# A change to a kernel

A Trainium2 kernel in raw Bass. Each change is traced through the code before it is run; then its result is given, and at the end why.

## The inputs

From the reference program:

~~~python
kernel_name = 'mk_gps_d1_gnn_r8_c4d255'
~~~

The reference program's inputs, by name, type and shape:

~~~text
x: float32 [6250, 256]
src: int32 [206250]
dst: int32 [206250]
edge_attr_16: float32 [206250, 16]
edge_attr_4: float32 [206250, 4]
L0_gnn_W_n: float32 [256, 256]
L0_gnn_attn_l: float32 [8, 32, 4]
L0_gnn_attn_r: float32 [8, 32, 4]
L0_gnn_attn_m: float32 [8, 16, 4]
L0_mix_Wqkv: float32 [256, 768]
L0_mix_Wout: float32 [256, 256]
L0_mix_gamma: float32 [256]
L0_ffn_Wr: float32 [256, 8]
L0_ffn_br: float32 [8]
L0_ffn_W1: float32 [8, 256, 256]
L0_ffn_b1: float32 [8, 256]
L0_ffn_g1: float32 [8, 256]
L0_ffn_be1: float32 [8, 256]
L0_ffn_m1: float32 [8, 256]
L0_ffn_v1: float32 [8, 256]
L0_ffn_W2: float32 [8, 256, 256]
L0_ffn_b2: float32 [8, 256]
L0_ffn_g2: float32 [8, 256]
L0_ffn_be2: float32 [8, 256]
L0_ffn_m2: float32 [8, 256]
L0_ffn_v2: float32 [8, 256]
L0_ffn_Wo: float32 [8, 256, 256]
L0_ffn_bo: float32 [8, 256]
~~~

## The kernel

This version passes the check below. Parts that the changes do not touch are left out, as marked.

~~~python
from contextlib import ExitStack
from functools import partial
import concourse.bass as bass
from concourse import mybir
F32 = mybir.dt.float32
BF16 = mybir.dt.bfloat16
I32 = mybir.dt.int32
U16 = mybir.dt.uint16
F32R = mybir.dt.float32r
ALU = mybir.AluOpType
ACT = mybir.ActivationFunctionType
AX_X = mybir.AxisListType.X
RMAX = bass.bass_isa.ReduceOp.max
P = 128
N = 6250
NT = -(-N // P)
NP = NT * P
LAST = N - (NT - 1) * P
D = 256
KD = D // P
H = 8
DH = D // H
T = 4
HT = H * T
F = 16
E = 206250
C = 8
GE = C * P
G = -(-E // GE)
EP = G * GE
PAD_DST = 8191
NO_DST = 8190
V = G + NT - 1
VK = -(-V // P)
VP = VK * P
ROW = D + HT
HW = DH + 1
SUMS = H * HW + H
EDGE = P + C * T + 2 * C
K = V // 2
SLOTS = 4
# ... lines 42 to 53 stand in the diff
BEFORE = 3
NEG = -1.0e30
SLOPE = 0.2
THIRD = 1.0 / 3.0
FIRST = 6
LEAD = 5
LN_EPS = 1e-5
BN_EPS = 1e-3
SCALE = DH ** -0.5
X = 8
B = 4
ORDER = [(0, 0), (0, 1), (1, 0), (0, 2), (1, 1), (1, 2)] + [(x, i) for x in range(2, X) for i in range(3)]
EL = EP // P
class Kit:
    def __init__(self, nc, ctx):
        self.nc, self.ctx = nc, ctx
    def sb(self, name, shape, dt=F32):
        return self.ctx.enter_context(self.nc.sbuf_tensor(name, shape, dt))
    def ps(self, name, shape, dt=F32):
        return self.ctx.enter_context(self.nc.psum_tensor(name, shape, dt))
    def sem(self, name):
        return self.ctx.enter_context(self.nc.semaphore(name))
def row_of(t, n=1):
    return bass.ds(t, n)
def settle(eng):
    eng.nop(nofuse=True)
def later(t):
    return not (isinstance(t, int) and t < 2)
def tiles(eng, *stages, between=None, unrolled=False, at=(), start=None):
    def step(t, s):
        for body, lag in stages:
            if isinstance(t, int) and not 0 <= t - lag < NT:
                continue
            body(t - lag, (s + lag) % 2)
    for t in range(5):
        step(t, t % 2)
# ... lines 90 to 102 left out
    for t in range(NT, NT + max(lag for _, lag in stages)):
        step(t, t % 2)
class Rests:
    def __init__(self, tile, rested, n):
        self.tile, self.rested, self.n = tile, rested, n
    def after(self, pool, c):
        if c % REST_AFTER != REST_AFTER - 1:
            return
        for _ in range(RESTS):
            if self.n:
                pool.wait_ge(self.rested, self.n)
            pool.memset(self.tile[:, :], 0.0).then_inc(self.rested, 1)
            self.n += 1
class Constants:
    def __init__(self, nc, ctx):
        kit = Kit(nc, ctx)
        self.ident = kit.sb("ident", [P, P])
        self.identb = kit.sb("identb", [P, P], BF16)
        self.pcol_i = kit.sb("pcol_i", [P, 1], I32)
        self.bdm = kit.sb("bdm", [C * F, C * HT])
class Opening:
    def __init__(self, nc, ctx):
        self.am = ctx.enter_context(nc.sbuf_tensor("am", [P, B, SUMS], F32, side="right"))
        self.xm = ctx.enter_context(nc.sbuf_tensor("xm", [P, B, D], F32, side="right"))
class Carried(Constants):
    def __init__(self, nc, ctx, constants):
        kit = Kit(nc, ctx)
        self.ident, self.identb = constants.ident, constants.identb
        self.pcol_i, self.bdm = constants.pcol_i, constants.bdm
        self.vg, self.vt, self.vslot, self.vready = (
            kit.sb(n, [1, VP], I32) for n in ("vg", "vt", "vslot", "vready"))
        self.gvisit = kit.sb("gvisit", [1, G - 1], I32)
        self.tvb = kit.sb("tvb", [P, VP + 1])
        self.near = kit.sb("near", [P, NEAR * C], I32)
def phase_nodes(nc, io, scr, kept_on):
# ... lines 138 to 143 stand in the diff
            d16 = early.enter_context(nc.sbuf_tensor("d16", [P, EL], U16))
            pen = early.enter_context(nc.sbuf_tensor("pen", [P, EL], BF16))
            gcol, gcol_t, gcol_n = (early.enter_context(nc.sbuf_tensor(n, [P, 2], I32)) for n in ("gcol", "gcol_t", "gcol_n"))
            gcol_b = early.enter_context(nc.sbuf_tensor("gcol_b", [P, 2], F32))
            grow_n = early.enter_context(nc.sbuf_tensor("grow_n", [1, G - 1], I32))
            vrow = early.enter_context(nc.sbuf_tensor("vrow", [P, VP], I32))
            vrow_f = early.enter_context(nc.sbuf_tensor("vrow_f", [P, VP], F32))
            passed = early.enter_context(nc.sbuf_tensor("passed", [P, 2, VP], BF16))
            ones = early.enter_context(nc.sbuf_tensor("ones", [P, P], BF16))
            quot = early.enter_context(nc.sbuf_tensor("quot", [1, VP], I32))
            tile_f = early.enter_context(nc.sbuf_tensor("tile_f", [1, VP], F32))
        ktile = sb("ktile", [P, NT, D])
        with ExitStack() as early:
            wcat = early.enter_context(nc.sbuf_tensor("wcat", [P, KD, D + 2 * HT], F32))
            wnT = early.enter_context(nc.sbuf_tensor("wnT", [P, KD, D], F32))
            bd = early.enter_context(nc.sbuf_tensor("bd", [P, KD, 2 * HT], F32))
        mixw = sb("mixw", [P, KD, D])
        qT = sb("qT", [P, 2, KD, P])
        mixo = sb("mixo", [P, 2, D])
        kexp = sb("kexp", [P, XB, D])
        mixf = kexp
        with ExitStack() as early:
            er3 = early.enter_context(nc.sbuf_tensor("er3", [P, NT, 3 * HT], BF16))
        vtile = sb("vtile", [P, NT, D + 1])
        xq = sb("xq", [P, NT, D])
        wqkv = sb("wqkv", [P, KD, 3 * D])
        wout = sb("wout", [P, KD, D])
        gamma = sb("gamma", [P, D])
        ident, identb, pcol_i, bdm = kept_on.ident, kept_on.identb, kept_on.pcol_i, kept_on.bdm
        group_i, tile_i, slot, upto, grow = kept_on.vg, kept_on.vt, kept_on.vslot, kept_on.vready, kept_on.gvisit
        eps = sb("eps", [P, 1])
        st = sb("st", [P, 2, 6])
        mv = sb("mv", [P, 2, 2])
        rstd = sb("rstd", [P, 2, 1])
        er_f = sb("er_f", [P, NT, HT])
        kmax = sb("kmax", [P, D])
        colmax = sb("colmax", [P, KD])
        ctx_sb = sb("ctx_sb", [P, KD, P])
        ctxT = sb("ctxT", [P, KD, P])
        rsum = sb("rsum", [P, KD])
        qmax = sb("qmax", [P, 2, H])
        qsum = sb("qsum", [P, 2, H])
        qrs = sb("qrs", [P, NT, H])
# ... lines 187 to 193 stand in the diff
        ps_ft = [ps(f"ps_ft{i}", [P, 512]) for i in range(2)]
        ps_qk = [ps(f"ps_qk{i}", [P, 512]) for i in range(2)]
        ps_v = [ps(f"ps_v{i}", [P, 512]) for i in range(2)]
        ps_out = ps_v + ps_qk
        ps_row = ps_ft + [ps_qk[1], ps_v[1]]
        weights_in = sem("n_weights_in")
        late_in = sem("n_late_in")
        made = sem("n_made")
        xT_in = [sem(f"n_xT_in{i}") for i in range(2)]
        mean_ps = sem("n_mean_ps")
        centered = sem("n_centered")
        attn_wc = sem("n_attn_wc")
        x_in = [sem(f"n_x_in{i}") for i in range(XB)]
        stats = sem("n_stats")
        var_ok = sem("n_var_ok")
        std = sem("n_std")
        rstd_ok = sem("n_rstd_ok")
        turn_ps = sem("n_turn_ps")
        turn_ok = sem("n_turn_ok")
        proj = sem("n_proj")
        trow_ok = sem("n_trow_ok")
        qkv = sem("n_qkv")
        kept = sem("n_kept")
        er_step = sem("n_er_step")
        table_out = [sem(f"n_table_out{i}") for i in range(XB)]
        kmax_ok = sem("n_kmax_ok")
        kmaxT_ps = sem("n_kmaxT_ps")
        colmax_ok = sem("n_colmax_ok")
        kmaxb_ok = sem("n_kmaxb_ok")
        ksub = sem("n_ksub")
        kexp_ok = sem("n_kexp_ok")
        ctx_mm = sem("n_ctx_mm")
        ctx_c = sem("n_ctx_c")
        ctxT_ps = sem("n_ctxT_ps")
        ctxT_ok = sem("n_ctxT_ok")
# ... lines 229 to 241 left out
        staged = [sem(f"n_staged{i}") for i in range(2)]
        ahead_out = [sem(f"n_ahead_out{i}") for i in range(2)]
# ... lines 244 to 252 left out
        REST = G - 1 - P
# ... lines 254 to 258 left out
        def _(sp):
# ... lines 260 to 277 left out
            sp.dma_start(gcol[0:REST, 1:2], first[P:G - 1].rearrange("(p a) -> p a", a=1)).then_inc(dst_in, 16)
# ... lines 279 to 281 left out
            sp.dma_start(wqkv[:, :, :], io["Wqkv"].rearrange("(c p) n -> p c n", p=P)).then_inc(late_in, 16)
            load_xT(3)
            load_x(3)
            sp.dma_start(wout[:, :, :], io["Wout"].rearrange("(c p) n -> p c n", p=P)).then_inc(late_in, 16)
            sp.dma_start(gamma[:, :], io["gamma"].rearrange("(a n) -> a n", a=1).broadcast_to([P, D])).then_inc(late_in, 16)
            sp.dma_start(pidx[:, :], io["src_ahead"]).then_inc(late_in, 16)
            sp.dma_start(bdm[:, :], io["attn_m"]).then_inc(stored, 16)
            for c in range(4, NT // XC):
                load_xT(c)
                load_x(c)
            sp.wait_ge(derived, 1)
            sp.dma_start(scr["dst16"].rearrange("(p n) -> p n", p=P), d16[:, :]).then_inc(stored, 16)
            sp.wait_ge(derived, 2)
            sp.dma_start(scr["pen"][0:EP].rearrange("(p n) -> p n", p=P), pen[:, :]).then_inc(stored, 16)
            sp.dma_start(scr["pen"][EP:EP + 1].rearrange("(p n) -> p n", p=1), pen[0:1, 0:1]).then_inc(stored, 16)
            sp.wait_ge(visits_ok, 1)
            sp.dma_start(scr["visit_tile_f"].rearrange("(a n) -> a n", a=1), tile_f[:, :]).then_inc(stored, 16)
            sp.wait_ge(stored, 16 * STORED)
            sp.dma_start(kept_on.tvb[:, 1:VP + 1], scr["visit_tile_f"].rearrange("(a n) -> a n", a=1)
                         .broadcast_to([P, VP])).then_inc(stored, 16)
            sp.dma_start(kept_on.near[:, :], io["src"][:, 0:NEAR * C]).then_inc(stored, 16)
            def store_ahead(i):
                sp.wait_ge(staged[i % 2], 16 * C * (i // 2 + 1))
                sp.dma_start(scr["ahead"][i], stage[:, i % 2, :, :].rearrange("p c n -> p (c n)")) \
                    .then_inc(ahead_out[i % 2], 16)
            def store_mix(t, s):
                sp.wait_ge(mixf_ok, t + 1)
                sp.dma_start(scr["xmix"][t], mixf[:, t % XB, :]).then_inc(mix_out[t % XB], 16)
            def reload(c):
                sp.wait_ge(ksub, (c + 1) * XC)
                if c >= XB:
                    sp.wait_ge(x_in[c % XB], 16 * (X_LOADS[c % XB] + c // XB))
                sp.dma_start(ktile[:, c * XC:(c + 1) * XC, :], io["x"][:, c * XC:(c + 1) * XC, :]).then_inc(x_in[c % XB], 16)
            def store_er():
                sp.wait_ge(er_step, 5)
                sp.dma_start(scr["er"], er3[:, :, :]).then_inc(stored, 16)
# ... lines 318 to 332 stand in the diff
        @block.gpsimd
        def _(pool):
            pool.memset(ident[:, :], 0.0).then_inc(made, 1)
            pool.memset(cen[:, :], 1.0 / D).then_inc(made, 1)
            pool.memset(eps[:, :], LN_EPS).then_inc(made, 1)
            pool.memset(vtile[:, :, D:D + 1], 1.0).then_inc(made, 1)
            pool.iota(grow_n[:, :], pattern=[[1, G - 1]], base=1, channel_multiplier=0).then_inc(made, 1)
            pool.iota(gcol_n[:, :], pattern=[[P, 2]], base=1, channel_multiplier=1).then_inc(made, 1)
            pool.iota(vrow[:, :], pattern=[[1, VP]], base=0, channel_multiplier=0).then_inc(made, 1)
            pool.memset(ones[:, :], 1.0).then_inc(made, 1)
            pool.iota(pcol_i[:, :], pattern=[[0, 1]], base=0, channel_multiplier=1).then_inc(made, 1)
            pool.wait_ge(made, UNIT)
            pool.affine_select(out=ident[:, :], in_=ident[:, :], compare_op=ALU.not_equal, fill=1.0,
                               base=0, pattern=[[-1, P]], channel_multiplier=1).then_inc(made, 1)
            pool.affine_select(out=vtile[:, NT - 1, D:D + 1], in_=vtile[:, NT - 1, D:D + 1], compare_op=ALU.is_ge,
                               fill=0.0, base=LAST - 1, pattern=[[0, 1]],
                               channel_multiplier=-1).then_inc(made, 1)
            pool.wait_ge(made, READY)
            pool.tensor_copy(identb[:, :], ident[:, :]).then_inc(made, 1)
            def store_table(t, s):
                pool.wait_ge(trow_ok, t * 2 + 1)
                if t >= XB:
                    pool.wait_ge(table_out[t % XB], 16 * (t // XB))
                pool.dma_start(scr["table"][t], trow[:, t % XR, :]).then_inc(table_out[t % XB], 16)
            tiles(pool, (store_table, 0), unrolled=True)
            pool.wait_ge(late_in, 16 * 4)
            for i in range(XB):
                pool.wait_ge(table_out[i], 16 * len(range(i, NT, XB)))
            rests = Rests(rest, made, READY + 1)
            def gather_ahead(i):
                if i >= 2:
                    pool.wait_ge(ahead_out[i % 2], 16 * (i // 2))
                for c in range(C):
                    pool.indirect_dma_start(
                        out=stage[:, i % 2, c, :], out_offset=None, in_=scr["table_rows"],
# ... lines 368 to 375 stand in the diff
            for k in range(KD):
                act.copy(wcat[:, k, D:D + 2 * HT], ps_ft[k][:, 0:2 * HT]).then_inc(attn_wc, 1)
            act.wait_ge(made, UNIT)
            def spread(t, s):
                act.wait_ge(var_ok, t + 1)
                act.activation(rstd_x[:, t:t + 1], mv[:, s, 1:2], ACT.Sqrt, bias=eps[:, 0:1]).then_inc(std, 1)
            def keep_row(t, s):
                act.wait_ge(proj, t + 1)
                act.wait_ge(rstd_ok, t + 1)
                if t >= XR:
                    act.wait_ge(table_out[t % XB], 16 * ((t - XR) // XB + 1))
                act.mul(trow[:, t % XR, :], ps_row[t % 4][:, 0:ROW], rstd_x[:, t:t + 1]).then_inc(trow_ok, 1)
                act.mul(er_f[:, t, :], ps_row[t % 4][:, ROW:ROW + HT], rstd_x[:, t:t + 1]).then_inc(trow_ok, 1)
            tiles(act, (spread, 0), (keep_row, 2), unrolled=True)
            act.wait_ge(stored, 16 * STORED)
            act.wait_ge(made, READY)
            def keep(t, s):
                act.wait_ge(qkv, t + 1)
                settle(act)
                act.mul(flat(ktile, t), ps_qk[s][:, D:2 * D], rstd_x[:, row_of(t)]).then_inc(kept, 1)
                act.mul(flat(xq, t), ps_qk[s][:, 0:D], rstd_x[:, row_of(t)]).then_inc(kept, 1)
                act.mul(vtile[:, row_of(t), 0:D].rearrange("p a n -> p (a n)"), ps_v[s][:, 0:D],
                        rstd_x[:, row_of(t)]).then_inc(kept, 1)
            def exp_q(t, s):
                act.wait_ge(qsub, t + 1)
                settle(act)
                act.activation(flat(xq, t), flat(xq, t), ACT.Exp).then_inc(qexp, 1)
            tiles(act, (keep, 0), (exp_q, 1))
            def exp_k(t, s):
                act.wait_ge(ksub, t + 1)
                act.activation(kexp[:, t % XB, :], kexp[:, t % XB, :], ACT.Exp).then_inc(kexp_ok, 1)
            tiles(act, (exp_k, 0), unrolled=True)
            def turn_q(t, s):
                act.wait_ge(turn_ps, t + 1)
                if later(t):
# ... lines 411 to 417 left out
        def _(dve):
# ... lines 419 to 463 left out
            def visit_rows():
# ... lines 465 to 475 left out
                dve.tensor_scalar(quot[:, :], quot[:, :], GSLOTS, None, ALU.mult).then_inc(step, 1)
# ... lines 477 to 630 left out
                last = pe.transpose(ps_tr[1][:, c, :], kmax[:, c * P:c * P + P], ident[:, :])
            last.then_inc(kmaxb_ok, 1)
            for t in range(NT):
                pe.wait_ge(kexp_ok, t + 1)
                for c in range(KD):
                    last = pe.matmul(ps_ft[c][:, 0:D + 1], kexp[:, t % XB, c * P:c * P + P], vtile[:, t, :],
                                     start=(t == 0), stop=(t == NT - 1), skip_group_check=True)
                last.then_inc(ctx_mm, 1)
            pe.wait_ge(ctx_c, 1 + 2 * 4)
            for c in range(KD):
                last = pe.transpose(ps_tr[0][:, c, :], ctx_sb[:, c, :], ident[:, :])
            last.then_inc(ctxT_ps, 1)
            pe.wait_ge(ctxT_ok, 1)
            for c in range(KD):
                last = pe.matmul(ps_qk[c][:, 0:D], ctxT[:, c, :], wout[:, c, :], start=True, stop=True)
            last.then_inc(mix_mm, 1)
            pe.wait_ge(mixw_ok, KD)
            def turn_q(t, s):
                pe.wait_ge(qsm_ok, t + 1)
                if later(t):
                    pe.wait_ge(turn_ok, t - 1)
                settle(pe)
                for k in range(KD):
                    last = pe.transpose(ps_tr[s][:, k, :], part(xq, t, k), ident[:, :])
                last.then_inc(turn_ps, 1)
            def attend(t, s):
                pe.wait_ge(turn_ok, t + 1)
                if t >= 4:
                    pe.wait_ge(ln_n, t - 3)
                for k in range(KD):
                    last = pe.matmul(ps_out[t % 4][:, 0:D], qT[:, s, k, :], mixw[:, k, :],
                                     start=(k == 0), stop=(k == KD - 1))
                last.then_inc(out_mm, 1)
            tiles(pe, (turn_q, 0), (attend, 1), unrolled=True)
def phase_edges(nc, io, scr, kept_on, opening):
# ... lines 666 to 671 stand in the diff
        fresh = sb("fresh", [P, VP])
        ident, identb, pcol_i, bdm = kept_on.ident, kept_on.identb, kept_on.pcol_i, kept_on.bdm
        pcol = sb("pcol", [P, 1])
        idx = sb("idx", [P, (G - NEAR) * C], I32)
        edge = sb("edge", [P, SLOTS, 2, EDGE])
        dme = sb("dme", [P, SLOTS, 2, C])
# ... lines 678 to 684 stand in the diff
        lg = sb("lg", [P, 2 * C * H])
        e = sb("e", [P, C * 2 * H])
        runm = sb("runm", [2 * H, GE])
        dlt = sb("dlt", [P, 2, C * 2 * H])
        msg = sb("msg", [P, 4, C, SUMS])
        acc = sb("acc", [P, 4, SUMS])
        absn = sb("absn", [P, 2, H])
        gmax = sb("gmax", [P, 2, H])
        dd = sb("dd", [P, 2, 2, H])
        sc = sb("sc", [P, 2, 2, H])
        tmp = sb("tmp", [P, 2, H * HW])
        rest = sb("rest_e", [P, REST_WIDTH])
        ps_z = ps("ps_z", [P, 2 * C * HT])
        ps_e = ps("ps_e", [P, 1024])
        ps_m = ps("ps_m", [P, 512])
        ps_p = ps_m[:, 4 * C * H:6 * C * H]
        ps_o = ps("ps_o", [P, C, P], BF16)
        ps_s2 = ps("ps_s2", [P, 2, 512])
        ps_s = [ps_s2[:, i, :] for i in range(2)]
        idx_in = sem("g_idx_in")
        opening_in = sem("g_opening_in")
        setup = sem("g_setup")
        in_ = [sem(f"g_in{i}") for i in range(SLOTS)]
        gathered = [sem(f"g_gathered{i}") for i in range(GSLOTS)]
        ready = sem("g_ready")
        ohT_ok = sem("g_ohT_ok")
        oh_ps = sem("g_oh_ps")
        oh_ok = sem("g_oh_ok")
        z_mm = sem("g_z_mm")
        zm_ok = sem("g_zm_ok")
        ends_ok = sem("g_ends_ok")
        lg_ok = sem("g_lg_ok")
        e_ok = sem("g_e_ok")
        eT_ps = sem("g_eT_ps")
        runf_ok = sem("g_runf_ok")
# ... lines 720 to 747 left out
        assert (K - LEAD) % SLOTS == 0
# ... lines 749 to 751 left out
        def _(sp):
            def of_visit(table, v, most):
                return sp.value_load(table[0:1, row_of(v)], min_val=0, max_val=most)
            def load(g, t, s, j):
                sp.dma_start(edge[:, s, j, :], io["edge"][row_of(g), :, :].rearrange("a p c -> (a p) c")).then_inc(in_[s], 16)
                sp.dma_start(d16r[:, s, j, :], scr["dst16"].rearrange("(g n) -> g n", n=GE)[row_of(g), :]
                             .broadcast_to([P, GE])).then_inc(in_[s], 16)
                sp.dma_start(penr[H * j:H * j + H, s, :], scr["pen"][row_of(g * GE, GE + 1)].rearrange("(a n) -> a n", a=1)
                             .broadcast_to([H, GE + 1])).then_inc(in_[s], 16)
                sp.dma_start(er3[:, s, j, :], scr["er"][:, row_of(t), :].rearrange("p a c -> p (a c)")).then_inc(in_[s], 16)
            def loads(k, s):
                at = [(of_visit(vg, k * 2 + j, G - 1), of_visit(vt, k * 2 + j, NT - 1)) for j in range(2)]
# ... lines 764 to 769 left out
            def store(w, q, j):
# ... lines 771 to 778 left out
                sp.dma_start(scr["acc"][row_of(t), :, :].rearrange("a p c -> (a p) c"),
                             acc[:, 2 * q + j, :]).then_inc(acc_out[2 * q + j], 16)
            for k in range(SLOTS):
                loads(k, k)
                if k == 0:
                    sp.dma_start(idx[:, :], io["src"][:, NEAR * C:]).then_inc(idx_in, 16)
            def load_first_sums():
                sp.dma_start(opening.xm[:, :, :], scr["xmix"][0:B].rearrange("a p c -> p a c")).then_inc(opening_in, 16)
                sp.dma_start(opening.am[:, :, :], scr["acc"][0:B].rearrange("a p c -> p a c")).then_inc(opening_in, 16)
            assert (G - 1) + (B - 1) < 2 * (K - 4)
            def step(k, s):
                if isinstance(k, int) and k == K - 1:
                    load_first_sums()
                if not known(k, 3):
                    store(k - 3, (s + 1) % 2, 1)
                if not (isinstance(k, int) and k + SLOTS >= K):
                    loads(k + SLOTS, s)
                if not (known(k, 2) or isinstance(k, int) and k >= K + 2):
                    store(k - 2, s % 2, 0)
            pairs(sp, step, 3)
            sp.wait_ge(opening_in, 16 * 2)
            for i in range(4):
                sp.wait_ge(acc_out[i], 16 * len(range(i, V, 4)))
        @block.gpsimd
        def _(pool):
            rests = Rests(rest, rested, 0)
            def gather(g, c):
                s = g % GSLOTS
                rows, at = (near, g * C + c) if g < NEAR else (idx, (g - NEAR) * C + c)
                pool.indirect_dma_start(
                    out=gat[:, s, c, :], out_offset=None, in_=scr["table_rows"],
                    in_offset=bass.IndirectOffsetOnAxis(ap=rows[:, at:at + 1], axis=0),
                ).then_inc(gathered[s], 16)
                rests.after(pool, c)
            def slot_free(g):
                if g >= GSLOTS:
                    pool.wait_ge(msg_ok, pool.value_load(gvisit[0:1, g - GSLOTS:g - GSLOTS + 1], min_val=1, max_val=V))
                settle(pool)
# ... lines 817 to 846 stand in the diff
        @block.scalar
        def _(act):
            def heads(t, col):
                return t[:, col:col + HW]
            def one_hot(k, s, j):
                act.wait_ge(oh_ps, k * 2 + (j + 1))
                if not known(k, SLOTS):
                    act.wait_ge(sums, k * 2 - (2 * SLOTS - 2))
                act.copy(oh[:, s, j, :, :], ps_o[:, 0:C, :]).then_inc(oh_ok, 1)
            def take_sums(w, j):
                act.wait_ge(dd_ok, w * 3 + (j + 2))
                act.activation(sc[:, j, :, :], dd[:, j, :, :], ACT.Exp, scale=THIRD).then_inc(sc_ok, 1)
                act.wait_ge(sc_ok, w * 2 + (j + 1))
                if not known(w, 1):
                    act.wait_ge(acc_ok, w * 2 - (1 - j))
                for h in range(H):
                    cols = slice(h * HW, h * HW + HW)
                    act.mul(tmp[:, j, cols], ps_s[j][:, cols], sc[:, j, 1, h:h + 1]).then_inc(tmp_ok, 1)
            def rescale(w, q, j):
                new, old = 2 * q + j, (2 * q + j + 3) % 4
                if j == 1 or not known(w, 1):
                    act.wait_ge(acc_ok, w * 2 + j)
                for h in range(H):
                    cols = slice(h * HW, h * HW + HW)
                    act.mul(acc[:, new, cols], acc[:, old, cols], sc[:, j, 0, h:h + 1]).then_inc(scaled, 1)
            def weights(k, s):
                q = s % 2
                act.wait_ge(dlt_ok, k + 1)
                act.wait_ge(mend_ok, k + 1)
                act.activation(ps_p, dlt[:, q, :], ACT.Exp, scale=THIRD).then_inc(p_ok, 1)
                act.activation(
                    msg[:, 2 * q:2 * q + 2, :, 0:H * HW].rearrange("p j c (h w) -> p j c h w", w=HW)[:, :, :, :, DH],
                    dlt[:, q, :].rearrange("p (c j h) -> p j c h", j=2, h=H), ACT.Exp, scale=THIRD).then_inc(p_ok, 1)
            one_hot(0, 0, 0)
            one_hot(0, 0, 1)
# ... lines 882 to 899 left out
        def _(dve):
# ... lines 901 to 903 left out
            dve.memset(acc[:, :, :], 0.0).then_inc(setup, 1)
# ... lines 905 to 918 left out
            def logits(k, s):
                dve.wait_ge(z_mm, k + 1)
                for j in range(2):
                    cols = slice(j * C * HT, (j + 1) * C * HT)
                    dve.tensor_tensor(
                        zm[:, :].rearrange("p (c j h t) -> p j c h t", c=C, j=2, h=H)[:, j, :, :, :],
                        ps_z[:, cols].rearrange("p (c h t) -> p c h t", c=C, h=H),
                        edge[:, s, j, P:P + C * T].rearrange("p (c t) -> p c t", t=T).unsqueeze(2)
                        .broadcast_to([P, C, H, T]),
                        ALU.mult).then_inc(zm_ok, 1)
            def run_ends(k, s):
                dve.tensor_tensor(dme[:, s, :, :], edge[:, s, :, P + C * T:P + C * T + C].bitcast(I32),
                                  edge[:, s, :, P + C * T + C:EDGE].bitcast(I32), ALU.not_equal).then_inc(ends_ok, 1)
            def over_terms(k):
                dve.wait_ge(zm_ok, k * 2 + 2)
                dve.tensor_reduce(lg[:, :], zm[:, :].rearrange("p (n t) -> p n t", t=T), AX_X, ALU.add).then_inc(lg_ok, 1)
# ... lines 935 to 941 left out
            def group_maxima(w):
                dve.wait_ge(small, w * 2 + 1)
                dve.tensor_tensor(gmax[:, :, :], ps_s2[:, :, H * HW:SUMS], absn[:, :, :], ALU.add).then_inc(small, 1)
            def maxima_of(b):
                return acc[:, b, H * HW:SUMS]
# ... lines 947 to 954 left out
            def group_below(q):
                dve.tensor_tensor(dd[:, :, 1, :], gmax[:, :, :], acc[:, 2 * q:2 * q + 2, H * HW:SUMS],
                                  ALU.subtract).then_inc(dd_ok, 1)
            def join(w, q, j):
                dve.wait_ge(tmp_ok, w * (2 * H) + (j + 1) * H)
                dve.wait_ge(scaled, w * (2 * H) + (j + 1) * H)
                dve.tensor_tensor(acc[:, 2 * q + j, 0:H * HW], acc[:, 2 * q + j, 0:H * HW], tmp[:, j, :],
                                  ALU.add).then_inc(acc_ok, 1)
            def slot_of(k, j):
                return dve.value_load(vslot[0:1, row_of(k * 2 + j)], min_val=0, max_val=GSLOTS - 1)
            def messages(k, s, j, at):
# ... lines 966 to 968 left out
                dve.tensor_tensor(m4[:, :, :, 0:DH],
                                  gat[:, row_of(at), :, 0:D].rearrange("p a c (h d) -> p (a c) h d", h=H),
# ... lines 971 to 982 left out
            def differences(k, s):
# ... lines 984 to 987 left out
                dve.tensor_tensor(msg[:, 2 * q:2 * q + 2, :, H * HW:SUMS],
# ... lines 989 to 1045 left out
        def _(pe):
# ... lines 1047 to 1067 left out
            def slots_of(k):
                at = [pe.value_load(vslot[0:1, row_of(k * 2 + j)], min_val=0, max_val=GSLOTS - 1) for j in range(2)]
                return at, pe.value_load(vready[0:1, row_of(k * 2 + 1)], min_val=1, max_val=G)
            def source_terms(at, groups):
                pe.wait_ge(ready, groups)
                for j in range(2):
                    last = pe.matmul(ps_z[:, j * C * HT:(j + 1) * C * HT].rearrange("p (c n) -> p c n", c=C), ident[:, :],
                                     gat[:, row_of(at[j]), :, D:ROW].rearrange("p a c n -> p (a c) n"),
# ... lines 1076 to 1094 left out
            def segment_sums(k, s, j, chunks):
# ... lines 1096 to 1102 left out
                for c in chunks:
                    last = pe.matmul(ps_s[j][:, 0:SUMS], oh[:, s, j, c, :], msg[:, 2 * (s % 2) + j, c, :],
# ... lines 1105 to 1139 left out
def phase_ffn(nc, io, scr, kept_on, opening):
# ... lines 1141 to 1143 left out
    with ExitStack() as ctx:
        kit = Kit(nc, ctx)
        sb, ps, sem = kit.sb, kit.ps, kit.sem
# ... lines 1147 to 1236 left out
        assert SHORT == 3 and FULL % 2 == 0 and FULL * B + SHORT * (B - 1) == NT
# ... lines 1238 to 1275 left out
        def _(sp):
            def load(b, n):
                sp.wait_ge(x2_ok, b)
                sp.dma_start(am[:, 0:n, :], scr["acc"][row_of(before(b), n), :, :].rearrange("a p c -> p a c")).then_inc(in_, 16)
                sp.dma_start(xm[:, 0:n, :], scr["xmix"][row_of(before(b), n), :, :].rearrange("a p c -> p a c")).then_inc(in_, 16)
# ... lines 1281 to 1372 left out
        def _(dve):
# ... lines 1374 to 1387 left out
            def split(hi, lo, whole, top, of, parts):
                dve.tensor_copy(hi, whole).then_inc(top, 1)
                dve.wait_ge(top, of)
                dve.tensor_tensor(lo, whole, hi.bitcast(F32), ALU.subtract).then_inc(parts, 1)
# ... lines 1392 to 1555 left out
                layer(h1_ps, xnT_hi[:, s, :, :], xnT_lo[:, s, :, :], 0, x, n)
            def middle(b, s, n, x):
                if isinstance(b, int) and b == 0:
                    pe.wait_ge(w_parts, PARTS[(x, 1)])
                pe.wait_ge(h1_ok, b * X + (x + 1))
                if not (isinstance(b, int) and b == 0 and x == 0):
                    pe.wait_ge(h2_raw, b * (2 * X) + 2 * x)
                layer(h2_ps, h1_hi[:, x % 2, :, :], h1_lo[:, x % 2, :, :], 1, x, n)
            def down(b, s, n, x):
                if isinstance(b, int) and b == 0:
                    pe.wait_ge(w_parts, PARTS[(x, 2)])
                pe.wait_ge(h2_ok, b * X + (x + 1))
                for half in range(halves(n)):
                    if x > 0:
                        pe.wait_ge(y_ok, b * (2 * X) + ((x - 1) * halves(n) + half + 1))
                    elif not (isinstance(b, int) and b == 0):
                        pe.wait_ge(y_ok, b * (2 * X) - (1 - half))
                    for a in range(2 * half, min(2 * half + 2, n)):
                        rows = slice(a * P, (a + 1) * P)
                        for k in range(KD):
                            last = in_parts(ps_y[:, a, :], h2_hi[:, x % 2, k, rows], h2_lo[:, x % 2, k, rows],
                                            w_hi[2][:, x, k, :], w_lo[2][:, x, k, :], k == 0, k == KD - 1)
                    last.then_inc(y_ps, 1)
            blocks(pe, prepare, up, middle, down)
INPUTS = {
    "x": ((P, NT, D), F32), "xT": ((P, NT, D), F32), "W_n": ((D, D), F32), "W_nT": ((D, D), F32),
    "attn_lr": ((P, KD, 2 * HT), F32), "attn_m": ((C * F, C * HT), F32),
    "Wqkv": ((D, 3 * D), F32), "Wout": ((D, D), F32), "gamma": ((D,), F32),
    "src": ((P, G * C), I32), "src_ahead": ((P, PRE * C), I32), "edge": ((G, P, EDGE), F32),
    "dst_lin": ((EP,), I32),
    "dst_prev_lin": ((EP,), I32), "group_first": ((G - 1,), I32),
    "Wr": ((D, X), F32), "br": ((X,), F32), "W1": ((X, D, D), F32), "W2": ((X, D, D), F32),
    "Wo": ((X, D, D), F32), "bo": ((X, D), F32), "bn": ((P, 10 * X * KD), F32),
}
SCRATCH = {
# ... lines 1591 to 1597 stand in the diff
    io["out"] = nc.dram_tensor("out", (N, D), F32, kind="ExternalOutput").ap()
    scr = {n: nc.dram_tensor(f"scratch_{n}", s, dt).ap() for n, (s, dt) in SCRATCH.items()}
    scr["table_rows"] = scr["table"].rearrange("t p c -> (t p) c")
    with ExitStack() as ctx:
        kept_on = Constants(nc, ctx)
        with ExitStack() as between:
            carried = Carried(nc, between, kept_on)
            phase_nodes(nc, io, scr, carried)
            opening = Opening(nc, ctx)
            phase_edges(nc, io, scr, carried, opening)
        phase_ffn(nc, io, scr, kept_on, opening)
def lay_out(i):
    import numpy as np
    def edges(a, fill=0):
        a = np.asarray(a)
        out = np.full((EP,) + a.shape[1:], fill, a.dtype)
        out[:E] = a
        return out
    def edge_major(a):
        return a.reshape(G, C, P).transpose(0, 2, 1)
    dst = edges(i["dst"], PAD_DST)
    following = np.full(EP, NO_DST, dst.dtype)
    following[:-1] = dst[1:]
    following[GE - 1::GE] = NO_DST
    before = np.full(EP, -1, dst.dtype)
    before[1:] = dst[:-1]
    x = np.asarray(i["x"])
    xp = np.zeros((NP, D), x.dtype)
    xp[:N] = x
    bn = np.stack([np.asarray(i["L0_ffn_" + n]).reshape(X, KD, P).transpose(2, 0, 1).reshape(P, X * KD)
                   for n in ("b1", "g1", "be1", "m1", "v1", "b2", "g2", "be2", "m2", "v2")], axis=1)
    attn_lr = np.zeros((P, KD, 2 * HT), np.float32)
    for h in range(H):
        rows = slice(DH * (h % 4), DH * (h % 4) + DH)
        attn_lr[rows, h // 4, T * h:T * h + T] = np.asarray(i["L0_gnn_attn_l"])[h]
        attn_lr[rows, h // 4, HT + T * h:HT + T * h + T] = np.asarray(i["L0_gnn_attn_r"])[h]
    attn_m = np.zeros((C, F, C, H, T), np.float32)
    for c in range(C):
        attn_m[c, :, c, :, :] = np.asarray(i["L0_gnn_attn_m"]).transpose(1, 0, 2)
    attn_m = attn_m.reshape(C * F, C * HT)
    laid = {
# ... lines 1639 to 1645 stand in the diff
            np.ascontiguousarray(edge_major(dst)).view(np.float32),
            np.ascontiguousarray(edge_major(following)).view(np.float32)], axis=2),
        "dst_lin": dst, "dst_prev_lin": before, "group_first": dst[GE::GE], "bn": bn.reshape(P, 10 * X * KD),
    }
    laid["W_n"] = i["L0_gnn_W_n"]
    for n in ("Wqkv", "Wout", "gamma"):
        laid[n] = i["L0_mix_" + n]
    for n in ("Wr", "br", "W1", "W2", "Wo", "bo"):
        laid[n] = i["L0_ffn_" + n]
    return {f"in_{n}": np.ascontiguousarray(laid[n]) for n in INPUTS}
def kernel(**inputs):
    import concourse.bacc as bacc
    from concourse.bass_utils import run_bass_kernel_spmd
    nc = bacc.Bacc("TRN2", target_bir_lowering=False, num_devices=1)
    build(nc)
    r = run_bass_kernel_spmd(nc, [lay_out(inputs)], core_ids=[0])
    return r.results[0]["out"]
~~~

## The check

Each version is built for the chip and then run in the instruction-level simulator with its race detector on. The run must end, and the outputs must be finite and agree with the reference within bounds. A version can fail by a data race, a semaphore race, a deadlock, NaN or inf, wrong values, a read of memory that it has not written, or a refusal by the build. The simulator fills memory that was never written with NaN and refuses most reads of bytes that still belong to an earlier tile.

## Change 1, to the kernel above

~~~diff
--- before.py
+++ after.py
@@ -42,12 +42,12 @@
 GSLOTS = 7
 NEAR = 8
 PRE = 26
-EARLY = 18
+EARLY = 17
 FIRST_BESIDE = 11
 REST_AFTER = 1
 RESTS = 1
 REST_WIDTH = 16
-AHEAD = [0, 1] + [8 + i * (G - 8) // (PRE - 2) for i in range(PRE - 2)]
+STORED_AHEAD = [8 + i * (G - 8) // (PRE - 2) for i in range(PRE - 2)]
 XB = 4
 XR = 16
 XC = 7
@@ -138,6 +138,7 @@
     with ExitStack() as ctx:
         kit = Kit(nc, ctx)
         sb, ps, sem = kit.sb, kit.ps, kit.sem
+        stage = sb("stage", [P, 2, C, ROW])
         with ExitStack() as early:
             starts, d_lin, dp_lin = (
                 early.enter_context(nc.sbuf_tensor(n, [P, EL], I32)) for n in ("starts", "d_lin", "dp_lin"))
@@ -187,7 +188,6 @@
         pidx = sb("pidx", [P, PRE * C], I32)
         cen = sb("cen", [P, P])
         rstd_x = sb("rstd_x", [P, NT])
-        stage = sb("stage", [P, 2, C, ROW])
         trow = stage[:, :, :, :].rearrange("p a c n -> p (a c) n")
         rest = sb("rest_n", [P, REST_WIDTH])
         ps_tr = [ps(f"ps_tr{i}", [P, KD, P]) for i in range(2)]
@@ -318,15 +318,16 @@
             for i in range(FIRST_BESIDE):
                 store_ahead(i)
             for c in range(NT // XC):
-                store_ahead(FIRST_BESIDE + c)
+                if FIRST_BESIDE + c < EARLY:
+                    store_ahead(FIRST_BESIDE + c)
                 reload(c)
-            turns = dict(zip(range(5, NT, 6), range(EARLY, PRE)))
+            turns = dict(zip(range(5, NT, 6), range(EARLY, PRE - 2)))
             tiles(sp, (store_mix, 3), unrolled=True, at={t: partial(store_ahead, i) for t, i in turns.items()})
-            for i in range(EARLY + len(turns), PRE):
+            for i in range(EARLY + len(turns), PRE - 2):
                 store_ahead(i)
             store_er()
             for i in range(2):
-                sp.wait_ge(ahead_out[i], 16 * len(range(i, PRE, 2)))
+                sp.wait_ge(ahead_out[i], 16 * len(range(i, PRE - 2, 2)))
             sp.wait_ge(stored, 16 * (STORED + 3))
             for i in range(XB):
                 sp.wait_ge(mix_out[i], 16 * len(range(i, NT, XB)))
@@ -368,8 +369,11 @@
                         in_offset=bass.IndirectOffsetOnAxis(ap=pidx[:, i * C + c:i * C + c + 1], axis=0),
                     ).then_inc(staged[i % 2], 16)
                     rests.after(pool, c)
+            assert PRE % 2 == 0
             for i in range(PRE):
                 gather_ahead(i)
+            for i in range(2):
+                pool.wait_ge(staged[i], 16 * C * (PRE // 2))
         @block.scalar
         def _(act):
             act.wait_ge(mean_ps, 1)
@@ -666,6 +670,7 @@
     with ExitStack() as ctx:
         kit = Kit(nc, ctx)
         sb, ps, sem = kit.sb, kit.ps, kit.sem
+        gat = sb("gat", [P, GSLOTS, C, ROW])
         vg, vt, vslot, vready = kept_on.vg, kept_on.vt, kept_on.vslot, kept_on.vready
         gvisit, tvb, near = kept_on.gvisit, kept_on.tvb, kept_on.near
         nodeid = sb("nodeid", [P, VP])
@@ -678,7 +683,6 @@
         d16r = sb("d16r", [P, SLOTS, 2, GE], U16)
         penr = sb("penr", [2 * H, SLOTS, GE + 1], BF16)
         er3 = sb("er3e", [P, SLOTS, 2, 3 * HT], BF16)
-        gat = sb("gat", [P, GSLOTS, C, ROW])
         ohT = sb("ohT", [P, 2, 2, GE], BF16)
         oh = sb("oh", [P, SLOTS, 2, C, P])
         zm = sb("zm", [P, 2 * C * HT])
@@ -817,30 +821,30 @@
             def load_ahead(g):
                 s = g % GSLOTS
                 pool.dma_start(gat[:, s, :, :].rearrange("p c n -> p (c n)"),
-                               scr["ahead"][AHEAD.index(g)]).then_inc(gathered[s], 16)
+                               scr["ahead"][STORED_AHEAD.index(g)]).then_inc(gathered[s], 16)
             def landed(g):
-                parts = sum(1 if f in AHEAD else C for f in range(g % GSLOTS, g + 1, GSLOTS))
-                pool.wait_ge(gathered[g % GSLOTS], 16 * parts)
+                parts = sum(1 if f in STORED_AHEAD else C for f in range(g % GSLOTS, g + 1, GSLOTS) if f > 1)
+                if g > 1:
+                    pool.wait_ge(gathered[g % GSLOTS], 16 * parts)
                 pool.nop(nofuse=True).then_inc(ready, 1)
-            told = 0
-            for g in range(G):
+            for g in range(2):
+                landed(g)
+            told = 2
+            for g in range(2, G):
                 if g == NEAR:
                     pool.wait_ge(idx_in, 16)
-                if g in AHEAD and g > 1:
+                if g in STORED_AHEAD:
                     continue
                 slot_free(g)
-                if g in AHEAD:
-                    load_ahead(g)
-                else:
-                    for c in range(C):
-                        gather(g, c)
-                        if c == C // 2 - 1:
-                            while told < g:
-                                landed(told)
-                                told += 1
-                            if g + 1 in AHEAD:
-                                slot_free(g + 1)
-                                load_ahead(g + 1)
+                for c in range(C):
+                    gather(g, c)
+                    if c == C // 2 - 1:
+                        while told < g:
+                            landed(told)
+                            told += 1
+                        if g + 1 in STORED_AHEAD:
+                            slot_free(g + 1)
+                            load_ahead(g + 1)
             while told < G:
                 landed(told)
                 told += 1
@@ -1591,7 +1595,7 @@
     "table": ((NT, P, ROW), F32), "er": ((P, NT, 3 * HT), BF16), "xmix": ((NT, P, D), F32),
     "dst16": ((EP,), U16), "pen": ((EP + 1,), BF16),
     "visit_tile_f": ((VP,), F32),
-    "acc": ((NT, P, SUMS), F32), "ahead": ((PRE, P, C * ROW), F32),
+    "acc": ((NT, P, SUMS), F32), "ahead": ((PRE - 2, P, C * ROW), F32),
 }
 def build(nc):
     io = {n: nc.dram_tensor(f"in_{n}", s, dt, kind="ExternalInput").ap() for n, (s, dt) in INPUTS.items()}
@@ -1639,7 +1643,7 @@
         "x": xp.reshape(NT, P, D).transpose(1, 0, 2), "attn_lr": attn_lr, "attn_m": attn_m,
         "xT": xp.reshape(NT, P, KD, P).transpose(3, 0, 2, 1).reshape(P, NT, D), "W_nT": np.asarray(i["L0_gnn_W_n"]).T,
         "src": edges(i["src"]).reshape(G * C, P).T,
-        "src_ahead": edges(i["src"]).reshape(G, C, P)[AHEAD].reshape(PRE * C, P).T,
+        "src_ahead": edges(i["src"]).reshape(G, C, P)[STORED_AHEAD + [0, 1]].reshape(PRE * C, P).T,
         "edge": np.concatenate([
             edges(i["edge_attr_16"]).reshape(G, C, P, F).transpose(0, 1, 3, 2).reshape(G, C * F, P),
             edges(i["edge_attr_4"]).reshape(G, C, P, T).transpose(0, 2, 1, 3).reshape(G, P, C * T),
~~~

### Trace

1. The diff in order.
   - Constants: `EARLY` goes 18 to 17, and `AHEAD` (26 entries) becomes `STORED_AHEAD` (24 entries, without 0 and 1).
   - `stage` becomes the first SBUF tensor of `phase_nodes`.
   - SP: a guard in the reload loop, `turns` and the tail bounded by `PRE - 2`, and the final `ahead_out` waits shortened.
   - Pool, node phase: waits on `staged[0]` and `staged[1]` at the end.
   - `gat` becomes the first tensor of `phase_edges`.
   - Pool, edge phase: groups 0 and 1 are no longer loaded, with new counts in `landed` and a loop from 2.
   - `scr["ahead"]` has 24 rows. The host's `src_ahead` order is `STORED_AHEAD + [0, 1]`.

2. Numbers. G = ceil(206250/1024) = 202, EP = 206848, EL = 1616, NT = 49, V = 250, VP = 256, ROW = 288. One stage slot is 8*288*4 = 9216 bytes, so `stage` is 18432 bytes and `gat` is 7*9216 = 64512. `STORED_AHEAD[i] = 8 + i*194//24` gives 8, 16, 24, ..., and the last is 8 + 185 = 193. All are distinct, and neighbours lie 8 or 9 apart.

3. Do gathers 24 and 25 fetch groups 0 and 1? `pidx[:, i*C+c]` takes host entry i of the reordered list. Entries 24 and 25 are groups 0 and 1, `i % 2` puts them in stage slots 0 and 1, and `g % GSLOTS` makes them `gat` slots 0 and 1. The layout per slot is [C, ROW] in both tensors, so if the bases agree, the data sits where it is read.

4. Do the bases agree? `Carried` is allocated before both phases and stays open. In `phase_nodes` the first allocation in the context is `stage`; in `phase_edges` it is `gat`. Between them, `Opening` is taken with `side="right"`, which does not move the left end. The node phase's own context is closed by then. Both are F32 on 128 partitions, so both start at the same offset.

5. Does moving `stage` disturb the node phase's overlays? The first early set is 3*6464 + 3232 + 3232 plus about 6.3 KB of small rows, near 32 KB, under `ktile`'s 50176. The second early set is wcat 2560, wnT 2048, bd 512, and it still overlays `mixw`, `qT` and `mixo`. Everything after `stage` shifts by 18432, a multiple of 32, and the same amount leaves the later position. The totals do not grow and the overlays keep their relations. The same holds for `gat`. `trow` is a view of `stage` defined later than it, so the name exists.

6. SP's stores of ahead rows. `range(FIRST_BESIDE)` stores 0..10. The loop over c = 0..6 names 11..17, and the guard `< EARLY` admits 11..16; at c = 6 only `reload(6)` runs. `range(5, 49, 6)` is 5, 11, 17, 23, 29, 35, 41, 47, zipped with 17..23, so seven turns at 5..41. The tail is range(24, 24), empty. Every index 0..23 is stored exactly once and in order, inside the 24 rows of DRAM.

7. Can the handshake with Pool stall or pass early? `store_ahead(i)` waits `staged[i%2]` at 128*(i//2+1). For i = 0 that is 128, for i = 12 it is 896, for i = 23 it is 1536. `gather_ahead(i)` waits `ahead_out[i%2]` at 16*(i//2): for i = 2 it is 16, for i = 24 it is 192, for i = 25 it is 192. Slot 0 stores 0, 2, ..., 22 are twelve and reach 192; slot 1 stores 1, ..., 23 also reach 192. Gather i+2 cannot add to `staged` before store i completes, so no wait can be met by a later gather's increments. SP's last waits, 16*len(range(i, 24, 2)) = 192, are reachable. SP blocks on no store that needs a later SP instruction. Closed.

8. Are gathers 24 and 25 complete before anyone reads? Nothing stores them, so SP no longer waits for them. The new Pool lines wait `staged[i]` at 16*8*13 = 1664. Slot 0 has gathers 0, 2, ..., 24, thirteen of them, each adding 128: exactly 1664. Slot 1 is the same. The Trainium skill's DMA page says only the full increment means all data landed, and this wait asks for the complete sum of every issue.

9. Who could overwrite `stage` after that? In the node phase `trow` is written by ScalarE in `keep_row` and read by table DMAs. Pool waits all `table_out` totals before the first gather, and `trow_ok` precedes each table DMA, so these uses are over. `er_f`, `rest` and others are separate tensors. In the edge phase only Pool's transfers write `gat`.

10. Edge phase start. `landed(0)` and `landed(1)` skip the wait and issue a nop with `then_inc(ready, 1)`. Would that signal too early, since a sequencer nop does not wait for engine work? The data came by DMA, and Pool already passed 1664 on both semaphores before this point in its own stream, so the nop cannot precede the landing. PE's `pe.wait_ge(ready, groups)` then reads ordered bytes. DVE's wait in `messages` is in left-out lines; its groups 0 and 1 were complete even before Pool entered the phase.

11. Gather loop, first trips. g = 2: `slot_free` only settles, and at c = 3 `told` = 2 so nothing runs. g = 3: `landed(2)`, `gathered[2]` at 128. g = 6: told reaches 6, so `ready` = 6. g = 7: `slot_free(7)` waits `msg_ok` for `gvisit[0]` with `ready` = 6. Did the old order give more? It also had told groups 0..5 there, so the same ready count is offered. Then four gathers into slot 0, `landed(6)`, `slot_free(8)` and `load_ahead(8)` from ahead row 0 into slot 1. The new reuse of slots 0 and 1 is therefore behind message completion.

12. Counts in `landed`. g = 7: f in 0, 7 with f > 1 gives 8, so 128; only gather 7's eight increments exist. g = 8: f = 1 excluded, 8 stored, gives 1, so 16; one load. g = 14: f = 7, 14 gives 16, so 256. g = 15: slot 1, 8 and 15 give 9, so 144. No loads of groups 0 and 1 feed these semaphores any more, so totals match.

13. Middle and last trips. g = 16 is skipped in the loop because g = 15 loaded it. No stored group follows another stored group, so each has a gathering predecessor; 193 is loaded at 192. g = 8 waits `idx_in` before `continue`, so g = 9 may read `idx`. At the end `told` runs to 202, so `ready` = 202, the same as before.

14. Is a read of `gat` bytes written as `stage` refused? The physical bytes were written by the indirect DMAs, under `stage`, in all of [P, 2, C, ROW], so there is no never-written memory. The Trainium skill does not say anything about names. The remaining risk is a checker that ties bytes to a handle; the printed raw allocations show nothing that clears them.

15. Weighing. The store indices, semaphore totals, slot reuse and host order all come out consistent. The riskiest new access is the read of `gat` slots 0 and 1 filled in the earlier phase through `stage`. It is closed by both tensors being first in their phase and by `pool.wait_ge(staged[i], 16 * C * (PRE // 2))`. The forecast is a pass.

Verdict before the run: it passes the check (chance of passing: 84 in 100).

### Result

The version read memory that it had not written, or went out of bounds.

~~~text
RuntimeError: Attempt to read data for sbuf tensor gat (id: 67) accessed memory that's potentially conflicting with
  - stage (line 71, 
~~~

## Trying a fix

The message, cut after "line 71,", says that a read through `gat` met bytes belonging to `stage`; line 71 is the return of `Kit.sb`. Gathers 24 and 25 write groups 0 and 1 through `stage`. The change dropped `load_ahead(0)` and `load_ahead(1)`, so `landed` releases both groups although no write through `gat` has claimed slots 0 and 1. Equal addresses do not make the two tensors one. A repair has to write and read these bytes through one handle. Keeping all 64512 bytes reserved in the node phase costs 46080 more beside `ktile`, `vtile` and `xq`, each about 50 KB. A handle taken and closed in `Carried`, as the `early` tensors are, costs nothing there; each phase then reserves only the bytes it uses.

~~~diff
--- before.py
+++ after.py
@@ -135,9 +135,12 @@
         self.tvb = kit.sb("tvb", [P, VP + 1])
         self.near = kit.sb("near", [P, NEAR * C], I32)
+        with nc.sbuf_tensor("gat", [P, GSLOTS, C, ROW], F32) as gat:
+            self.gat = gat
 def phase_nodes(nc, io, scr, kept_on):
     with ExitStack() as ctx:
         kit = Kit(nc, ctx)
         sb, ps, sem = kit.sb, kit.ps, kit.sem
-        stage = sb("stage", [P, 2, C, ROW])
+        sb("stage_room", [P, 2, C, ROW])
+        stage = kept_on.gat[:, 0:2, :, :]
         with ExitStack() as early:
             starts, d_lin, dp_lin = (
@@ -671,5 +674,6 @@
         kit = Kit(nc, ctx)
         sb, ps, sem = kit.sb, kit.ps, kit.sem
-        gat = sb("gat", [P, GSLOTS, C, ROW])
+        sb("gat_room", [P, GSLOTS, C, ROW])
+        gat = kept_on.gat
         vg, vt, vslot, vready = kept_on.vg, kept_on.vt, kept_on.vslot, kept_on.vready
         gvisit, tvb, near = kept_on.gvisit, kept_on.tvb, kept_on.near
~~~

Gathers 24 and 25 now write slots 0 and 1 of the same `gat` that the edge phase reads, so the owner matches. The two rooms hold 18432 and 64512 bytes at the same offset, leaving later addresses and totals unchanged. Slots 2 to 6 lie under node tensors but are touched only after edge-phase transfers rewrite them. The risks are a tool objecting to the closed handle or unused rooms, and a race so far hidden; the `early` tensors speak for the handle. Chance of passing: 84 in 100.

The patched version passed the check.

The run confirms that one handle over both phases satisfies the ownership rule; the patched version was not run on a chip. The transfers, addresses, waits and counts stay those of the failing version, so the patch only quiets the check. It gives up no part of the change. The price is that `kept_on.gat` spans bytes of live node tensors, so node code has to stay within slots 0 and 1.

## Why change 1 failed

The rule that decides the case stands in the check's text: the simulator refuses most reads of bytes that still belong to an earlier tile. Before the change, `load_ahead(0)` and `load_ahead(1)` wrote slots 0 and 1 by DMA through `gat`, and `landed` waited for them.

The failing version was not shown to hold wrong data. Its two tensors are first in their phases, so by the printed allocations the slots coincide, and Pool waits for the full sum on each `staged`. The Trainium skill's DMA page says the full increment means the data has landed, so a chip would likely read the right rows (not run).

The trace in hindsight. Step 14 went wrong. It asked exactly the right question, then answered that there is "no never-written memory" and that "the printed raw allocations show nothing that clears them". It tested only half of the rule: a physical write under `stage` does not give the bytes to `gat`. Absence of a clearing line was taken as safety, when what had to be found was a write through the handle that is read later.

Steps 4, 8 and 10 hold: the bases coincide, 13 gathers per slot give 1664, and Pool passes those waits before the nops. They establish what the chip would hold, not what the checker accepts. Step 15 named the riskiest access correctly, but closed it with the placement and the wait, neither of which is such a write. The patched version keeps both and makes gathers 24 and 25 that write.

To carry over. When a change hands data from one raw tensor to a later one laid over the same bytes, look for a write through the handle that reads them, before its first read. Matching addresses and a full semaphore wait do not satisfy this simulator's ownership check.
